# A change to a kernel

A Trainium2 kernel in raw Bass for eight cores. Each change is traced through the code before it is run; then its result is given, and at the end why.

## The inputs

From the reference program:

~~~python
kernel_name = 'mk_adaln_d1_jaxref_1024_08621f'
def setup_inputs(seed: int = 0):
    np.random.seed(seed)
    _w = jnp.asarray
    def _L0_attn_setup():
        import jax, jax.numpy as jnp
        import numpy as np
        B, L, D = (8, 4096, 1024)
        EPS = 1e-05
        key = jax.random.key(seed)
        ks = jax.random.split(key, 8)
        s = 0.02
        return {'x': jax.random.normal(ks[0], (B, L, D), dtype=jnp.float32), 'decay': jnp.full((D,), 0.9, dtype=jnp.float32), 'Wr': jax.random.normal(ks[1], (D, D), dtype=jnp.float32) * s, 'br': jnp.zeros((D,), dtype=jnp.float32), 'Wg': jax.random.normal(ks[2], (D, D), dtype=jnp.float32) * s, 'bg': jnp.zeros((D,), dtype=jnp.float32), 'Wo': jax.random.normal(ks[3], (D, D), dtype=jnp.float32) * s, 'bo': jnp.zeros((D,), dtype=jnp.float32), 'ln_w': jnp.ones((D,), dtype=jnp.float32), 'ln_b': jnp.zeros((D,), dtype=jnp.float32)}
    _L0_attn_in = _L0_attn_setup()
    def _L0_ffn_setup():
        import jax, jax.numpy as jnp
        import numpy as np
        BITS = 8
        LORA_RANK = 16
        LORA_ALPHA = 32
        SCALING = LORA_ALPHA / LORA_RANK
        def fake_quant_weight(w, bits=BITS):
            qmax = 2.0 ** (bits - 1) - 1
            scale = jnp.max(jnp.abs(w)) / qmax
            wq = jnp.clip(jnp.round(w / scale), -qmax - 1, qmax) * scale
            return w + jax.lax.stop_gradient(wq - w)
        def qat_lora_linear(x, W, b, A, B):
            Wq = fake_quant_weight(W)
            base = jnp.einsum('bsi,oi->bso', x, Wq) + b
            lora = jnp.einsum('bsr,or->bso', jnp.einsum('bsi,ri->bsr', x, A), B)
            return base + SCALING * lora
        key = jax.random.key(seed)
        ks = jax.random.split(key, 9)
        d, f = (1024, 4096)
        s_in = 1.0 / np.sqrt(d)
        s_ff = 1.0 / np.sqrt(f)
        return {'hidden_states': jax.random.normal(ks[0], (4, 2048, d), jnp.float32), 'W_fc': jax.random.normal(ks[1], (f, d), jnp.float32) * s_in, 'b_fc': jnp.zeros((f,), jnp.float32), 'A_fc': jax.random.normal(ks[2], (LORA_RANK, d), jnp.float32) * s_in, 'B_fc': jnp.zeros((f, LORA_RANK), jnp.float32), 'W_proj': jax.random.normal(ks[3], (d, f), jnp.float32) * s_ff, 'b_proj': jnp.zeros((d,), jnp.float32), 'A_proj': jax.random.normal(ks[4], (LORA_RANK, f), jnp.float32) * s_ff, 'B_proj': jnp.zeros((d, LORA_RANK), jnp.float32)}
    _L0_ffn_in = _L0_ffn_setup()
    _L0_c = _w((lambda *s: np.random.randn(*s).astype(np.float32) * 0.05)(16, 1024))
    _L0_wmod = _w((lambda *s: np.random.randn(*s).astype(np.float32) * 0.05)(1024, 6 * 1024) * (1024 ** -0.5))
    _d = {
        "L0_attn_x": _L0_attn_in["x"],
        "L0_attn_decay": _L0_attn_in["decay"],
        "L0_attn_Wr": _L0_attn_in["Wr"],
        "L0_attn_br": _L0_attn_in["br"],
        "L0_attn_Wg": _L0_attn_in["Wg"],
        "L0_attn_bg": _L0_attn_in["bg"],
        "L0_attn_Wo": _L0_attn_in["Wo"],
        "L0_attn_bo": _L0_attn_in["bo"],
        "L0_attn_ln_w": _L0_attn_in["ln_w"],
        "L0_attn_ln_b": _L0_attn_in["ln_b"],
        "L0_ffn_W_fc": _L0_ffn_in["W_fc"],
        "L0_ffn_b_fc": _L0_ffn_in["b_fc"],
        "L0_ffn_A_fc": _L0_ffn_in["A_fc"],
        "L0_ffn_B_fc": _L0_ffn_in["B_fc"],
        "L0_ffn_W_proj": _L0_ffn_in["W_proj"],
        "L0_ffn_b_proj": _L0_ffn_in["b_proj"],
        "L0_ffn_A_proj": _L0_ffn_in["A_proj"],
        "L0_ffn_B_proj": _L0_ffn_in["B_proj"],
        "L0_c": _L0_c,
        "L0_wmod": _L0_wmod,
    }
    _x0 = _d["L0_attn_x"]
    _d["L0_attn_x"] = jax.random.normal(jax.random.fold_in(jax.random.key(seed), 1), (16, 2048, 1024), dtype=_x0.dtype)
    del _x0
    return _d
~~~

## The kernel

This version passes the check below. Parts that the changes do not touch are left out, as marked.

~~~python
import numpy as np
import concourse.bass as bass
import concourse.mybir as mybir
from concourse.bass_utils import run_bass_kernel_spmd
F32 = mybir.dt.float32
BF16 = mybir.dt.bfloat16
AF = mybir.ActivationFunctionType
ALU = mybir.AluOpType
AX = mybir.AxisListType
D = 1024
FF = 4096
NB = 2
L = 2048
KC = D // 128
FC = FF // 128
R = 16
EPS = 1e-5
RND = 12582912.0
NCH = L // 128
LAG = 2
NR = 6
WO_AT, LN2_AT, T2_AT, LF_AT, FC_AT = 4, 18, 30, 34, 36
LP_AT, PR_AT, OUT_AT = 69, 71, 104
LN_AT, TG_AT, Z_AT = 92, 106, 112
Q_AT = 10
def build_program():
    nc = bass.Bass("TRN2", target_bir_lowering=False)
    x_d = nc.dram_tensor("x", [NB, L, D], F32, kind="ExternalInput")
    c_d = nc.dram_tensor("cvec", [NB, D], F32, kind="ExternalInput")
    wmod_d = nc.dram_tensor("wmod", [D, 6 * D], F32, kind="ExternalInput")
    decay_d = nc.dram_tensor("decay", [D], F32, kind="ExternalInput")
    wr_d = nc.dram_tensor("Wr", [D, D], F32, kind="ExternalInput")
    br_d = nc.dram_tensor("br", [D], F32, kind="ExternalInput")
    wg_d = nc.dram_tensor("Wg", [D, D], F32, kind="ExternalInput")
    bg_d = nc.dram_tensor("bg", [D], F32, kind="ExternalInput")
    wo_d = nc.dram_tensor("Wo", [D, D], F32, kind="ExternalInput")
    bo_d = nc.dram_tensor("bo", [D], F32, kind="ExternalInput")
    lnw_d = nc.dram_tensor("ln_w", [D], F32, kind="ExternalInput")
    lnb_d = nc.dram_tensor("ln_b", [D], F32, kind="ExternalInput")
    wfc_d = nc.dram_tensor("W_fc", [FF, D], F32, kind="ExternalInput")
    bfc_d = nc.dram_tensor("b_fc", [FF], F32, kind="ExternalInput")
    afc_d = nc.dram_tensor("A_fc", [R, D], F32, kind="ExternalInput")
    Bfc_d = nc.dram_tensor("B_fc", [FF, R], F32, kind="ExternalInput")
    wpr_d = nc.dram_tensor("W_proj", [D, FF], F32, kind="ExternalInput")
    bpr_d = nc.dram_tensor("b_proj", [D], F32, kind="ExternalInput")
    apr_d = nc.dram_tensor("A_proj", [R, FF], F32, kind="ExternalInput")
    Bpr_d = nc.dram_tensor("B_proj", [D, R], F32, kind="ExternalInput")
    out_d = nc.dram_tensor("out", [NB, L, D], F32, kind="ExternalOutput")
    wqfc_h = nc.dram_tensor("wqfc_h", [FC, 128, D], BF16)
    wqpr_h = nc.dram_tensor("wqpr_h", [FC, 128, D], BF16)
    A = nc.alloc_sbuf_tensor
    wrT = A("wrT", [128, KC * D], BF16)
    wgT = A("wgT", [128, KC * D], BF16)
    woT = A("woT", [128, NB * KC * D], BF16)
    gb_rep = A("gb_rep", [128, NB * D], F32)
# ... lines 56 to 70 left out
    ps_sc = nc.alloc_psum_tensor("ps_sc", [128, 512], F32)
    ps_t = nc.alloc_psum_tensor("ps_t", [128, 512], F32)
    ps_f = nc.alloc_psum_tensor("ps_f", [128, 1024], F32)
    ps_p = nc.alloc_psum_tensor("ps_p", [128, 2048], F32)
    ps_tb = ps_t[:].bitcast(BF16)
    S = nc.alloc_semaphore
    DF, OM, BR, BG, LW, LB = 0, 8, 16, 24, 32, 40
    Z, ONE, RNDC = vecs[:, 48:49], vecs[:, 49:50], vecs[:, 50:51]
    NRND, IOT, EPSC = vecs[:, 51:52], vecs[:, 52:53], vecs[:, 53:54]
    MFC, IFC, MPR, IPR = (vecs[:, 54 + i:55 + i] for i in range(4))
    IFC2, IPR2 = vecs[:, 58:59], vecs[:, 59:60]
    cm_p0 = [nc.sbuf_tensor("woF", [128, KC * D], F32),
             nc.sbuf_tensor("wst", [128, 4 * D], F32),
             nc.sbuf_tensor("wmodf", [128, 4 * D], F32),
             nc.sbuf_tensor("mod_sb", [2, 6 * D], F32),
             nc.sbuf_tensor("brow", [64, D], F32),
             nc.sbuf_tensor("bo_keep", [128, D], F32),
             nc.sbuf_tensor("bp_keep", [128, D], F32),
             nc.sbuf_tensor("cT", [128, 2 * KC], F32),
             nc.sbuf_tensor("sel", [2, 256], F32),
             nc.sbuf_tensor("meanb", [128, 128], F32)]
# ... lines 92 to 104 left out
    WS = [(wg_d, wgT), (wr_d, wrT), (wo_d, woF)]
    MB = [ps_sc[0:2, :], ps_t[0:2, :], ps_f[0:2, 0:512], ps_f[0:2, 512:1024]]
    NVL = 10
# ... lines 108 to 126 left out
    def setup_gpsimd(gp):
        gp.wait_ge(s_one, 1)
        gp.iota(IOT, pattern=[[0, 1]], base=0, channel_multiplier=1, allow_small_or_imprecise_dtypes=True)
        gp.iota(id_f[:], pattern=[[1, 128]], base=0, channel_multiplier=0,
                allow_small_or_imprecise_dtypes=True).then_inc(s_iota, 1)
        for b in range(NB):
            gp.dma_start(cT[:, b * KC:(b + 1) * KC],
                         c_d.ap()[b:b + 1, :].rearrange("o (c p) -> p (o c)", p=128),
                         allow_slow_non_contiguous=True).then_inc(s_vld, 16)
        for q in range(3 * KC):
            if q >= 2:
# ... lines 138 to 142 left out
            if q == 1:
                for o, d in ((DF, decay_d), (BR, br_d), (BG, bg_d), (LW, lnw_d), (LB, lnb_d)):
                    gp.dma_start(vecs[:, o:o + 8], col(d), allow_slow_non_contiguous=True).then_inc(s_vld, 16)
                gp.dma_start(bfc_fm[:], col(bfc_d), allow_slow_non_contiguous=True).then_inc(s_vld, 16)
                gp.dma_start(brow[0:1, :], rowv(bo_d)).then_inc(s_vld, 16)
                gp.dma_start(brow[32:33, :], rowv(bpr_d)).then_inc(s_vld, 16)
# ... lines 149 to 245 left out
    def setup_scalar(sc):
# ... lines 247 to 262 left out
        sc.wait_ge(s_ltr, 1)
        sc.activation(afcT[:], ps_f[:, 0:KC * R], AF.Identity, bias=Z).then_inc(s_lev, 1)
        sc.wait_ge(s_ltr, 2)
        sc.activation(aprT[:], ps_f[:, 512:1024], AF.Identity, bias=Z).then_inc(s_lev, 1)
        for q in range(10):
            dst = bfcT[0:R, q * 512:(q + 1) * 512] if q < 8 else bprT[0:R, (q - 8) * 512:(q - 7) * 512]
            sc.wait_ge(s_ltr, q + 3)
            sc.activation(dst, ps_f[0:R, (q % 2) * 512:(q % 2 + 1) * 512], AF.Identity,
                          bias=vecs[0:R, 48:49]).then_inc(s_lev, 1)
    def setup_tensor(te):
# ... lines 273 to 296 left out
        for hh in range(2):
            o = ps_p[:, hh * 512:(hh + 1) * 512]
            for k in range(KC):
                te.matmul(o, lnbb[:, k * 128:(k + 1) * 128], woF[:, k * D + hh * 512:k * D + (hh + 1) * 512],
                          start=(k == 0), stop=False)
            te.matmul(o, ones1[0:1, :], brow[0:1, hh * 512:(hh + 1) * 512], start=False, stop=True)
        for hh in range(2):
            mm = te.matmul(ps_p[:, 1024 + hh * 512:1024 + (hh + 1) * 512], ones1[32:33, :],
                           brow[32:33, hh * 512:(hh + 1) * 512], start=True, stop=True)
            if hh == 1:
                mm.then_inc(s_bop, 1)
# ... lines 308 to 323 left out
        for b in range(NB):
# ... lines 325 to 328 left out
            for gi, off in enumerate((2 * D, 5 * D)):
                for hh in range(2):
                    mm = te.matmul(ps_p[:, gi * 1024 + hh * 512:gi * 1024 + (hh + 1) * 512],
                                   sel[:, b * 128:(b + 1) * 128],
                                   mod_sb[:, off + hh * 512:off + (hh + 1) * 512], start=True, stop=True)
                    if gi == 1 and hh == 1:
                        mm.then_inc(s_gar, 1)
        te.wait_ge(s_lld, 32)
        for k in range(KC):
            tr = te.transpose(ps_f[:, k * R:(k + 1) * R], wst[0:R, k * 128:(k + 1) * 128], id_f[0:R, 0:R])
            if k == KC - 1:
                tr.then_inc(s_ltr, 1)
        for j in range(FC):
            tr = te.transpose(ps_f[:, 512 + j * R:512 + (j + 1) * R], wst[32:32 + R, j * 128:(j + 1) * 128],
                              id_f[32:32 + R, 32:32 + R])
            if j == FC - 1:
                tr.then_inc(s_ltr, 1)
        te.wait_ge(s_bld, 16 * 40)
        for q in range(10):
            te.wait_ge(s_lev, q + 1)
            for jj in range(4):
                tr = te.transpose(ps_f[0:R, (q % 2) * 512 + jj * 128:(q % 2) * 512 + (jj + 1) * 128],
                                  lst_b[:, (4 * q + jj) * R:(4 * q + jj + 1) * R], id_f[:])
                if jj == 3:
# ... lines 353 to 361 left out
    UV, YH = 4096, 2048
# ... lines 363 to 390 left out
    s_gx, s_gs, s_gv, s_gd, s_gm, s_gn, s_gt, s_ge = (
        S("s_gx"), S("s_gs"), S("s_gv"), S("s_gd"), S("s_gm"), S("s_gn"), S("s_gt"), S("s_ge"))
    s_zmm, s_zev, s_uv = S("s_zmm"), S("s_zev"), S("s_uv")
    s_qml, s_qld, s_qout = ([S(f"{n}{i}") for i in range(2)] for n in ("s_qml", "s_qld", "s_qout"))
    s_wl = [S(f"s_wl{i}") for i in range(NR)]
# ... lines 396 to 402 left out
    s_lf, s_sf, s_lp, s_sp = S("s_lf"), S("s_sf"), S("s_lp"), S("s_sp")
    s_fmm, s_gelu, s_pmm, s_pev, s_oa, s_out = (
        S("s_fmm"), S("s_gelu"), S("s_pmm"), S("s_pev"), S("s_oa"), S("s_out"))
    def yi(k, b):
        return 8 * (k // 4) + 4 * b + k % 4
    def granules(po):
        f = lambda p: max(0, min(64, (p - Q_AT) * 64 // 88))
        return range(f(po), f(po + 1))
    def gran_src(g):
        if g < FC:
            return wfc_d.ap()[g * 128:(g + 1) * 128, :]
        r, qf = (g - FC) // 4, (g - FC) % 4
        return wpr_d.ap()[r * 128:(r + 1) * 128, qf * D:(qf + 1) * D]
    def gate_sync(sy, c):
        for b in range(NB):
            g = 2 * c + b
            if c:
                sy.wait_ge(s_gn, g - 1)
            if g:
                sy.wait_ge(s_gx, 16 * g)
            sy.dma_start(xg[:, b * D:(b + 1) * D],
                         x_d.ap()[b, c * 128:(c + 1) * 128, :]).then_inc(s_gx, 16)
    def out_x_sync(sy, c):
        for b in range(NB):
            g, o = 2 * c + b, (c % 2) * 2 + b
            if c >= 2:
                sy.wait_ge(s_out, 16 * (g - 3))
            if g:
                sy.wait_ge(s_xl, 16 * g)
            sy.dma_start(x1[:, o * D:(o + 1) * D],
                         x_d.ap()[b, c * 128:(c + 1) * 128, :]).then_inc(s_xl, 16)
    def store_sync(sy, c, b):
        g, o = 2 * c + b, (c % 2) * 2 + b
        sy.wait_ge(s_oa, 2 * (g + 1))
        if g:
            sy.wait_ge(s_out, 16 * g)
        sy.dma_start(out_d.ap()[b, c * 128:(c + 1) * 128, :], x1[:, o * D:(o + 1) * D]).then_inc(s_out, 16)
# ... lines 440 to 454 left out
    def max_sync(sy, g):
        if g >= 2:
            sy.wait_ge(s_red, 2 * (g - 1))
            sy.wait_ge(s_qml[g % 2], 16 * (g // 2))
        sy.dma_start(qload[:, (g % 2) * D:(g % 2 + 1) * D], gran_src(g)).then_inc(s_qml[g % 2], 16)
    def q_load_sync(sy, g):
        if g >= 2:
            sy.wait_ge(s_wq, g - 1)
            sy.wait_ge(s_qld[g % 2], 16 * (g // 2))
        else:
            sy.wait_ge(s_red, 128)
            sy.wait_ge(s_qml[g], 16 * 32)
        sy.dma_start(qload[:, (g % 2) * D:(g % 2 + 1) * D], gran_src(g)).then_inc(s_qld[g % 2], 16)
    def q_store_sync(sy, g):
        sy.wait_ge(s_qev, g + 1)
        if g >= 2:
            sy.wait_ge(s_qout[g % 2], 16 * (g // 2))
        src = qst[:, (g % 2) * D:(g % 2 + 1) * D]
        if g < FC:
            sy.dma_start(wqfc_h.ap()[g, :, :], src).then_inc(s_qout[g % 2], 16)
        else:
            r, qf = (g - FC) // 4, (g - FC) % 4
            sy.dma_start(wqpr_h.ap()[8 * qf:8 * (qf + 1), :, 128 * r:128 * (r + 1)].rearrange("j p c -> p j c"),
                         src.rearrange("p (j c) -> p j c", j=8)).then_inc(s_qout[g % 2], 16)
    def main_sync(sy):
        gate_sync(sy, 0)
        for w in range(NCH + LAG):
            c = w - LAG
            for po in range(128):
                if po == LN_AT and w + 1 < NCH:
                    gate_sync(sy, w + 1)
                if w == 0 and po == 0:
# ... lines 487 to 500 left out
                if po == 0:
                    out_x_sync(sy, c)
                if FC_AT - 6 <= po < FC_AT - 6 + 64:
                    ring_sync(sy, c, po - FC_AT + 6)
                if po == OUT_AT + 8:
                    store_sync(sy, c, 0)
                    store_sync(sy, c, 1)
        sy.wait_ge(s_out, 16 * 2 * NCH)
    def hist_gpsimd(gp, t):
        h0 = (t // 128 % 3) * YH + (t % 128) * 16
        gp.wait_ge(s_y, 2 * (t + 1))
        if t >= 384 and t % 128 == 0:
            gp.wait_ge(s_wo, 2 * (t // 128 - 2))
        gp.tensor_scalar(y_fm[:, h0:h0 + 16].rearrange("p (s x) -> p s x", s=2),
                         y_s[:, 64 * (t % 4):64 * (t % 4) + 64].rearrange("p (s x) -> p s x", s=2)[:, :, 17:32:2],
                         1.0, None, op0=ALU.mult).then_inc(s_hist, 1)
    def uv_gpsimd(gp, c, e):
        n = 8 * c + e
        uv3 = uv_st[:, (c % 2) * UV:(c % 2 + 1) * UV].rearrange("p (t x) -> p t x", x=32)
        cu = 16 * (e // 4) + 2 * (e % 4)
        gp.wait_ge(s_zev, n + 1)
        for b in range(NB):
            gp.tensor_scalar(uv3[:, :, cu + 8 * b], zt[:, (n % 2) * 256 + b * 128:(n % 2) * 256 + (b + 1) * 128],
# ... lines 524 to 531 left out
    def x_bias_gpsimd(gp, c, b):
        g, o = 2 * c + b, (c % 2) * 2 + b
        gp.wait_ge(s_xl, 16 * (g + 1))
        gp.tensor_tensor(x1[:, o * D:(o + 1) * D], x1[:, o * D:(o + 1) * D], bo_rep[:, b * D:(b + 1) * D],
                         op=ALU.add).then_inc(s_xa, 1)
    def x_bias2_gpsimd(gp, c, b):
        g, o = 2 * c + b, (c % 2) * 2 + b
        gp.wait_ge(s_an, g + 1)
        gp.tensor_tensor(x1[:, o * D:(o + 1) * D], x1[:, o * D:(o + 1) * D], bp_rep[:, b * D:(b + 1) * D],
                         op=ALU.add).then_inc(s_xb, 1)
    def out_add_gpsimd(gp, c, i):
        b, hh, o = i // 2, i % 2, (c % 2) * 2 + i // 2
        xs = x1[:, o * D + hh * 512:o * D + (hh + 1) * 512]
        gp.wait_ge(s_pev, 4 * c + i + 1)
        gp.wait_ge(s_xb, 2 * c + b + 1)
        gp.tensor_tensor(xs, xs, tmpo[:, (i % 2) * 512:(i % 2 + 1) * 512], op=ALU.add).then_inc(s_oa, 1)
    def main_gpsimd(gp):
        for e in range(KC):
            uv_gpsimd(gp, 0, e)
        for w in range(NCH + LAG):
            c = w - LAG
            for po in range(128):
                if w < NCH:
                    hist_gpsimd(gp, 128 * w + po)
                if Z_AT < po <= Z_AT + KC and w + 1 < NCH:
                    uv_gpsimd(gp, w + 1, po - Z_AT - 1)
                if c < 0:
                    continue
# ... lines 560 to 565 left out
    def var_vector(ve, st):
        ve.tensor_tensor(st[:, 2:11:8], st[:, 0:9:8], st[:, 0:9:8], op=ALU.mult)
        ve.drain()
        ve.tensor_tensor(st[:, 3:12:8], st[:, 1:10:8], st[:, 2:11:8], op=ALU.subtract)
    def rstd_vector(ve, st):
        ve.reciprocal(st[:, 4:13:8], st[:, 6:15:8])
        ve.drain()
        for b in range(NB):
            ve.tensor_scalar(st[:, 8 * b + 5:8 * b + 6], st[:, 8 * b:8 * b + 1], st[:, 8 * b + 4:8 * b + 5], -1.0,
                             op0=ALU.mult, op1=ALU.mult)
    def gate_var_vector(ve, c):
        ve.wait_ge(s_gs, 2 * c + 2)
        var_vector(ve, sg)
        ve.drain().then_inc(s_gv, 1)
    def gate_rstd_vector(ve, c):
        ve.wait_ge(s_gd, c + 1)
        rstd_vector(ve, sg)
        ve.drain().then_inc(s_gm, 1)
    def ln2_var_vector(ve, c):
        ve.wait_ge(s_as, 2 * c + 2)
        var_vector(ve, sa_)
        ve.drain().then_inc(s_av, 1)
    def ln2_rstd_vector(ve, c):
        ve.wait_ge(s_ad, c + 1)
        rstd_vector(ve, sa_)
        ve.drain().then_inc(s_am, 1)
    def y_var_vector(ve, c):
        var_vector(ve, sy_)
        ve.drain().then_inc(s_yv, 1)
    def y_rstd_vector(ve, c):
        ve.wait_ge(s_yd, c + 1)
        ve.reciprocal(sy_[:, 4:13:8], sy_[:, 6:15:8])
        ve.drain()
    def max_vector(ve, h):
        g, hh = h // 2, h % 2
        ve.wait_ge(s_qml[g % 2], 16 * (g // 2 + 1))
        ve.tensor_reduce(mx[:, 2:3], qload[:, (g % 2) * D + hh * 512:(g % 2) * D + (hh + 1) * 512], axis=AX.X,
                         op=ALU.max, apply_absolute_value=True)
        ve.drain()
        cl = 0 if g < FC else 1
        ve.tensor_tensor(mx[:, cl:cl + 1], mx[:, cl:cl + 1], mx[:, 2:3], op=ALU.max).then_inc(s_red, 1)
        ve.drain()
# ... lines 608 to 624 left out
    def round_vector(ve, g):
        iscale = IFC if g < FC else IPR
        q = qload[:, (g % 2) * D:(g % 2 + 1) * D]
        ve.wait_ge(s_qld[g % 2], 16 * (g // 2 + 1))
        ve.tensor_scalar(q, q, iscale, RND, op0=ALU.mult, op1=ALU.add).then_inc(s_qr, 1)
    def gram_vector(ve, c, b):
        o = 8 * b
        ve.wait_ge(s_wo, 2 * c + b + 1)
        ve.tensor_tensor(gjunk[:], ps_t[:, 0:128], id_f[:], op=ALU.mult)
        ve.tensor_scalar(sy_[:, o:o + 1], ps_t[:, 128:129], 1.0 / D, None, op0=ALU.mult)
        ve.drain()
        ve.tensor_reduce(sy_[:, o + 7:o + 8], gjunk[:], axis=AX.X, op=ALU.add).then_inc(s_gr, 1)
        ve.drain()
        ve.tensor_scalar(sy_[:, o + 1:o + 2], sy_[:, o + 7:o + 8], 1.0 / D, None, op0=ALU.mult)
        ve.drain()
    def att_vector(ve, c, i):
        b, hh, o = i // 2, i % 2, (c % 2) * 2 + i // 2
        xs = x1[:, o * D + hh * 512:o * D + (hh + 1) * 512]
        ve.wait_ge(s_xa, 2 * c + b + 1)
        ve.scalar_tensor_tensor(xs, ps_p[:, i * 512:(i + 1) * 512], sy_[:, 8 * b + 4:8 * b + 5], xs,
                                op0=ALU.mult, op1=ALU.add).then_inc(s_wev, 1)
    def out_vector(ve, c, i):
        b, hh = i // 2, i % 2
        ve.wait_ge(s_pmm, FC * (c + 1))
        if 4 * c + i >= 2:
            ve.wait_ge(s_oa, 4 * c + i - 1)
        ve.tensor_tensor(tmpo[:, (i % 2) * 512:(i % 2 + 1) * 512], ps_p[:, i * 512:(i + 1) * 512],
                         gb_rep[:, b * D + hh * 512:b * D + (hh + 1) * 512], op=ALU.mult).then_inc(s_pev, 1)
# ... lines 653 to 673 left out
    def main_vector(ve):
# ... lines 675 to 686 left out
        ve.drain().then_inc(s_y, 2)
        for w in range(NCH + LAG):
            c = w - LAG
            for po in range(128):
                if 0 < w < NCH or (w == 0 and po):
                    step_vector(ve, 128 * w + po)
                if po == LN_AT + 5 and w + 1 < NCH:
                    gate_var_vector(ve, w + 1)
                if po == LN_AT + 7 and w + 1 < NCH:
                    gate_rstd_vector(ve, w + 1)
                if w == 0:
# ... lines 698 to 706 left out
                if c < 0:
                    continue
                if po in (WO_AT + 4, WO_AT + 8):
                    gram_vector(ve, c, (po - WO_AT - 4) // 4)
                if po == WO_AT + 9:
                    y_var_vector(ve, c)
                if po == WO_AT + 11:
                    y_rstd_vector(ve, c)
                if WO_AT + 12 <= po < WO_AT + 16:
                    att_vector(ve, c, po - WO_AT - 12)
                if po == LN2_AT + 5:
                    ln2_var_vector(ve, c)
# ... lines 719 to 723 left out
    def sums_scalar(sc, src, st, b):
        sc.activation(junk[:], src, AF.Identity, bias=Z, scale=1.0 / D, accum_out=st[:, 8 * b:8 * b + 1])
        sc.drain()
        sc.activation(junk[:], src, AF.Square, bias=Z, scale=1.0 / 32.0,
                      accum_out=st[:, 8 * b + 1:8 * b + 2])
    def gate_sums_scalar(sc, c, b):
        sc.wait_ge(s_gx, 16 * (2 * c + b + 1))
        sums_scalar(sc, xg[:, b * D:(b + 1) * D], sg, b)
        sc.drain().then_inc(s_gs, 1)
    def gate_sd_scalar(sc, c):
        sc.wait_ge(s_gv, c + 1)
        sc.activation(sg[:, 6:15:8], sg[:, 3:12:8], AF.Sqrt, bias=EPSC).then_inc(s_gd, 1)
    def y_sd_scalar(sc, c):
        sc.wait_ge(s_yv, c + 1)
        sc.activation(sy_[:, 6:15:8], sy_[:, 3:12:8], AF.Sqrt, bias=EPSC).then_inc(s_yd, 1)
    def ln2_sd_scalar(sc, c):
        sc.wait_ge(s_av, c + 1)
        sc.activation(sa_[:, 6:15:8], sa_[:, 3:12:8], AF.Sqrt, bias=EPSC).then_inc(s_ad, 1)
    def gate_norm_scalar(sc, c, b):
        sc.wait_ge(s_gm, c + 1)
        if c:
            sc.wait_ge(s_gt, 2 * c + b - 1)
        sc.activation(tmg[:, b * D:(b + 1) * D], xg[:, b * D:(b + 1) * D], AF.Identity,
                      scale=sg[:, 8 * b + 4:8 * b + 5], bias=sg[:, 8 * b + 5:8 * b + 6]).then_inc(s_gn, 1)
    def gate_evac_scalar(sc, c, b):
        sc.wait_ge(s_gt, 2 * c + b + 1)
        if c:
            sc.wait_ge(s_zmm, KC * c)
            sc.wait_ge(s_uv, KC * c)
        for k in range(KC):
            ac = sc.activation(actG[:, k * 256 + b * 128:k * 256 + (b + 1) * 128], ps_tb[:, k * 128:(k + 1) * 128],
                               AF.Identity, scale=modc[:, 2 * k + b:2 * k + b + 1],
                               bias=modc[:, 16 + 2 * k + b:17 + 2 * k + b])
            if k == KC - 1:
                ac.then_inc(s_ge, 1)
    def gate_z_scalar(sc, c, e):
        n = 8 * c + e
        sc.wait_ge(s_zmm, n + 1)
        if n >= 2:
            sc.wait_ge(s_uv, n - 1)
        sc.activation(zt[:, (n % 2) * 256:(n % 2 + 1) * 256], ps_f[:, (e % 2) * 512:(e % 2) * 512 + 256],
                      AF.Sigmoid, bias=vecs[:, BG + e:BG + e + 1]).then_inc(s_zev, 1)
    def round_scalar(sc, g):
        sc.wait_ge(s_qr, g + 1)
        if g >= 2:
            sc.wait_ge(s_qtr, g - 1)
        sc.activation(qb[:, (g % 2) * D:(g % 2 + 1) * D], qload[:, (g % 2) * D:(g % 2 + 1) * D], AF.Identity,
                      bias=NRND).then_inc(s_wq, 1)
    def round_evac_scalar(sc, g):
        sc.wait_ge(s_qtr, g + 1)
        if g >= 2:
            sc.wait_ge(s_qout[g % 2], 16 * (g // 2))
        sc.activation(qst[:, (g % 2) * D:(g % 2 + 1) * D], ps_tb, AF.Identity, bias=Z).then_inc(s_qev, 1)
    def ln2_sums_scalar(sc, c, b):
        o = (c % 2) * 2 + b
        sc.wait_ge(s_wev, 4 * c + 2 * b + 2)
        sums_scalar(sc, x1[:, o * D:(o + 1) * D], sa_, b)
        sc.drain().then_inc(s_as, 1)
    def ln2_norm_scalar(sc, c, b):
        o = (c % 2) * 2 + b
        sc.wait_ge(s_am, c + 1)
        if c:
            sc.wait_ge(s_at, 2 * c + b - 1)
        sc.activation(tma[:, b * D:(b + 1) * D], x1[:, o * D:(o + 1) * D], AF.Identity,
                      scale=sa_[:, 8 * b + 4:8 * b + 5], bias=sa_[:, 8 * b + 5:8 * b + 6]).then_inc(s_an, 1)
    def ln2_evac_scalar(sc, c, b):
        sc.wait_ge(s_at, 2 * c + b + 1)
        if c:
            sc.wait_ge(s_fmm, FC * c)
        for k in range(KC):
            ac = sc.activation(actT[:, k * 256 + b * 128:k * 256 + (b + 1) * 128], ps_tb[:, k * 128:(k + 1) * 128],
                               AF.Identity, scale=modc[:, 32 + 2 * k + b:33 + 2 * k + b],
                               bias=modc[:, 48 + 2 * k + b:49 + 2 * k + b])
            if k == KC - 1:
                ac.then_inc(s_ae, 1)
    def lora_fc_scalar(sc, c):
        sc.wait_ge(s_lf, c + 1)
        if c:
            sc.wait_ge(s_fmm, FC * c)
        for q in range(4):
            ac = sc.activation(sfc[32 * q:32 * q + R, :], ps_t[32 * q:32 * q + R, 0:256], AF.Identity,
                               scale=vecs[32 * q:32 * q + R, 58:59], bias=vecs[32 * q:32 * q + R, 48:49])
            if q == 3:
                ac.then_inc(s_sf, 1)
    def lora_pr_scalar(sc, c):
        sc.wait_ge(s_lp, c + 1)
        if c:
            sc.wait_ge(s_pmm, FC * c)
        for q in range(4):
            ac = sc.activation(spr[32 * q:32 * q + R, :], ps_t[32 * q:32 * q + R, 0:256], AF.Identity,
                               scale=vecs[32 * q:32 * q + R, 59:60], bias=vecs[32 * q:32 * q + R, 48:49])
            if q == 3:
                ac.then_inc(s_sp, 1)
    def gelu_scalar(sc, c, j):
        sc.wait_ge(s_fmm, FC * c + j + 1)
        if j == 0:
            if c:
                sc.wait_ge(s_pmm, FC * c)
            else:
                sc.wait_ge(s_qout[0], 16 * 32)
                sc.wait_ge(s_qout[1], 16 * 32)
        sc.activation(h3[:, j * 256:(j + 1) * 256], ps_f[:, (j % 2) * 512:(j % 2) * 512 + 256], AF.Gelu,
                      scale=MFC, bias=bfc_fm[:, j:j + 1]).then_inc(s_gelu, 1)
    def main_scalar(sc):
        for b in range(NB):
            gate_sums_scalar(sc, 0, b)
        gate_sd_scalar(sc, 0)
        for b in range(NB):
            gate_norm_scalar(sc, 0, b)
        for b in range(NB):
            gate_evac_scalar(sc, 0, b)
        for e in range(KC):
            gate_z_scalar(sc, 0, e)
        for w in range(NCH + LAG):
            c = w - LAG
            for po in range(128):
                if w == 1:
                    for g in granules(po - 3):
                        round_scalar(sc, g)
                    for g in granules(po - 5):
                        round_evac_scalar(sc, g)
                if w + 1 < NCH:
                    if po in (LN_AT + 1, LN_AT + 3):
                        gate_sums_scalar(sc, w + 1, (po - LN_AT - 1) // 2)
                    if po == LN_AT + 6:
                        gate_sd_scalar(sc, w + 1)
                    if po in (LN_AT + 8, LN_AT + 10):
                        gate_norm_scalar(sc, w + 1, (po - LN_AT - 8) // 2)
                    if po in (TG_AT, TG_AT + 2):
                        gate_evac_scalar(sc, w + 1, (po - TG_AT) // 2)
                    if Z_AT <= po < Z_AT + KC:
                        gate_z_scalar(sc, w + 1, po - Z_AT)
                if c < 0:
                    continue
                if po == WO_AT + 10:
                    y_sd_scalar(sc, c)
                if po in (LN2_AT, LN2_AT + 2):
                    ln2_sums_scalar(sc, c, (po - LN2_AT) // 2)
                if po == LN2_AT + 6:
                    ln2_sd_scalar(sc, c)
                if po in (LN2_AT + 8, LN2_AT + 10):
                    ln2_norm_scalar(sc, c, (po - LN2_AT - 8) // 2)
                if po in (T2_AT, T2_AT + 2):
                    ln2_evac_scalar(sc, c, (po - T2_AT) // 2)
                if po == LF_AT:
                    lora_fc_scalar(sc, c)
                if FC_AT <= po < FC_AT + FC:
                    gelu_scalar(sc, c, po - FC_AT)
                if po == LP_AT:
                    lora_pr_scalar(sc, c)
    def step_tensor(te, t):
        prev = 64 * ((t - 1) % 4)
        for k in range(KC):
            if k % 4 == 0:
                te.wait_ge(s_y, 2 * t - 1 + k // 4)
            yk = prev + 32 * (k // 4) + 16 + 2 * (k % 4) + 1
            for h in (1, 0):
                for j in range(4):
                    mm = te.matmul(ps_sc[32 * j:32 * j + 2 + 2 * h, 0:128],
                                   y_s[:, yk - 16 * h:yk + 9:8],
                                   wrT[:, k * D + 256 * j + 128 * h:k * D + 256 * j + 128 * (h + 1)],
                                   start=(k == 0 and h == 1), stop=(k == KC - 1 and h == 0),
                                   skip_group_check=True)
                    if k == KC - 1 and h == 0 and j == 3:
                        mm.then_inc(s_mm, 1)
    def gate_tr_tensor(te, c, b):
        te.wait_ge(s_gn, 2 * c + b + 1)
        if b:
            te.wait_ge(s_ge, 2 * c + 1)
        elif c > LAG:
            te.wait_ge(s_sp, c - LAG)
        elif c == 2:
            te.wait_ge(s_qev, 64)
        elif c:
            te.wait_ge(s_ge, 2 * c)
        for k in range(KC):
            tr = te.transpose(ps_tb[:, k * 128:(k + 1) * 128],
                              tmg[:, b * D + k * 128:b * D + (k + 1) * 128], id_b[:])
            if k == KC - 1:
                tr.then_inc(s_gt, 1)
    def gate_z_tensor(te, c, e):
        n = 8 * c + e
        if e == 0:
            te.wait_ge(s_ge, 2 * c + 2)
            if c > LAG:
                te.wait_ge(s_gelu, FC * (c - LAG))
        if n >= 2:
            te.wait_ge(s_zev, n - 1)
        for k in range(KC):
            mm = te.matmul(ps_f[:, (e % 2) * 512:(e % 2) * 512 + 256],
                           wgT[:, k * D + e * 128:k * D + (e + 1) * 128], actG[:, k * 256:(k + 1) * 256],
                           start=(k == 0), stop=(k == KC - 1))
            if k == KC - 1:
                mm.then_inc(s_zmm, 1)
    def scale_tensor(te):
        te.wait_ge(s_red, 128)
        te.wait_ge(s_ge, 4)
        te.transpose(ps_t[0:1, 0:128], mx[:, 0:1], id_f[:])
        te.transpose(ps_t[0:1, 128:256], mx[:, 1:2], id_f[:]).then_inc(s_qft, 1)
        te.wait_ge(s_qfv, 1)
        te.matmul(ps_t[:, 256:260], ones1[0:1, :], mx[0:1, 4:8], start=True, stop=True).then_inc(s_qfb, 1)
    def round_tensor(te, g):
        te.wait_ge(s_wq, g + 1)
        if g:
            te.wait_ge(s_qev, g)
        else:
            te.wait_ge(s_qbc, 1)
        for k in range(KC):
            tr = te.transpose(ps_tb[:, k * 128:(k + 1) * 128],
                              qb[:, (g % 2) * D + k * 128:(g % 2) * D + (k + 1) * 128], id_b[:])
            if k == KC - 1:
                tr.then_inc(s_qtr, 1)
    def wo_tensor(te, c, b, u):
        if u == 0:
            te.wait_ge(s_hist, 128 * (c + 1))
            if b:
                te.wait_ge(s_gr, 2 * c + 1)
            else:
                te.wait_ge(s_ge, 2 * min(c + LAG + 1, NCH))
                if c:
                    te.wait_ge(s_pev, 4 * c)
                    te.wait_ge(s_sp, c)
        for k in (2 * u, 2 * u + 1):
            h0 = (c % 3) * YH + yi(k, b)
            yk = y_fm[:, h0:h0 + 16 * 127 + 1:16]
            for hh in range(2):
                te.matmul(ps_p[:, (2 * b + hh) * 512:(2 * b + hh + 1) * 512], yk,
                          woT[:, (b * KC + k) * D + hh * 512:(b * KC + k) * D + (hh + 1) * 512],
                          start=(k == 0), stop=(k == KC - 1), skip_group_check=True)
            te.matmul(ps_t[:, 0:128], yk, yk, start=(k == 0), stop=False, skip_group_check=True)
            mm = te.matmul(ps_t[:, 128:129], yk, onesb[:, 0:1], start=False, stop=(k == KC - 1),
                           skip_group_check=True)
            if k == KC - 1:
                mm.then_inc(s_wo, 1)
    def ln2_tr_tensor(te, c, b):
        te.wait_ge(s_an, 2 * c + b + 1)
        if b:
            te.wait_ge(s_ae, 2 * c + 1)
        else:
            te.wait_ge(s_gr, 2 * c + 2)
        for k in range(KC):
            tr = te.transpose(ps_tb[:, k * 128:(k + 1) * 128],
                              tma[:, b * D + k * 128:b * D + (k + 1) * 128], id_b[:])
            if k == KC - 1:
                tr.then_inc(s_at, 1)
    def lora_fc_tensor(te, c):
        te.wait_ge(s_ae, 2 * c + 2)
        for k in range(KC):
            mm = te.matmul(ps_t[32 * (k % 4):32 * (k % 4) + R, 0:256], afcT[:, k * R:(k + 1) * R],
                           actT[:, k * 256:(k + 1) * 256], start=(k < 4), stop=(k >= 4))
            if k == KC - 1:
                mm.then_inc(s_lf, 1)
    def fc_tensor(te, c, j):
        n = 64 * c + j
        te.wait_ge(s_wl[n % NR], 16 * (n // NR + 1))
        if j == 0:
            te.wait_ge(s_sf, c + 1)
            te.wait_ge(s_zev, KC * min(c + LAG + 1, NCH))
        if FC * c + j >= 2:
            te.wait_ge(s_gelu, FC * c + j - 1)
        o = ps_f[:, (j % 2) * 512:(j % 2) * 512 + 256]
        for k in range(KC):
            te.matmul(o, wring[:, (n % NR) * D + k * 128:(n % NR) * D + (k + 1) * 128],
                      actT[:, k * 256:(k + 1) * 256], start=(k == 0), stop=False)
        te.matmul(o, bfcT[:, j * 128:(j + 1) * 128], sfc[:], start=False, stop=True).then_inc(s_fmm, 1)
    def lora_pr_tensor(te, c):
        te.wait_ge(s_gelu, FC * (c + 1))
        te.wait_ge(s_sf, c + 1)
        for j in range(FC):
            mm = te.matmul(ps_t[32 * (j % 4):32 * (j % 4) + R, 0:256], aprT[:, j * R:(j + 1) * R],
                           h3[:, j * 256:(j + 1) * 256], start=(j < 4), stop=(j >= FC - 4))
            if j == FC - 1:
                mm.then_inc(s_lp, 1)
    def proj_tensor(te, c, j):
        n = 64 * c + FC + j
        te.wait_ge(s_wl[n % NR], 16 * (n // NR + 1))
        if j == 0:
            te.wait_ge(s_wev, 4 * (c + 1))
            te.wait_ge(s_gelu, FC * (c + 1))
        if j == FC - 1:
            te.wait_ge(s_sp, c + 1)
        for b in range(NB):
            for hh in range(2):
                mm = te.matmul(ps_p[:, (2 * b + hh) * 512:(2 * b + hh + 1) * 512],
                               h3[:, j * 256 + b * 128:j * 256 + (b + 1) * 128],
                               wring[:, (n % NR) * D + hh * 512:(n % NR) * D + (hh + 1) * 512],
                               start=(j == 0), stop=False, skip_group_check=True)
        if j == FC - 1:
            for b in range(NB):
                for hh in range(2):
                    mm = te.matmul(ps_p[:, (2 * b + hh) * 512:(2 * b + hh + 1) * 512],
                                   spr[:, b * 128:(b + 1) * 128], bprT[:, hh * 512:(hh + 1) * 512],
                                   start=False, stop=True, skip_group_check=True)
        mm.then_inc(s_pmm, 1)
    def main_tensor(te):
        for b in range(NB):
            gate_tr_tensor(te, 0, b)
        for e in range(KC):
            gate_z_tensor(te, 0, e)
        for w in range(NCH + LAG):
            c = w - LAG
            for po in range(128):
                if 0 < w < NCH or (w == 0 and po):
                    step_tensor(te, 128 * w + po)
                if w == 1:
                    if po == 1:
                        scale_tensor(te)
                    for g in granules(po - 5):
                        round_tensor(te, g)
                if w + 1 < NCH:
                    if po in (TG_AT, TG_AT + 2):
                        gate_tr_tensor(te, w + 1, (po - TG_AT) // 2)
                    if Z_AT <= po < Z_AT + KC:
                        gate_z_tensor(te, w + 1, po - Z_AT)
                if c < 0:
                    continue
                if WO_AT <= po < WO_AT + 8:
                    wo_tensor(te, c, (po - WO_AT) // 4, (po - WO_AT) % 4)
                if po in (T2_AT, T2_AT + 2):
                    ln2_tr_tensor(te, c, (po - T2_AT) // 2)
                if po == LF_AT:
                    lora_fc_tensor(te, c)
                if FC_AT <= po < FC_AT + FC:
                    fc_tensor(te, c, po - FC_AT)
                if po == LP_AT:
                    lora_pr_tensor(te, c)
                if PR_AT <= po < PR_AT + FC:
                    proj_tensor(te, c, po - PR_AT)
    with nc.Block() as blk:
        blk.sync(main_sync)
        blk.gpsimd(main_gpsimd)
        blk.vector(main_vector)
        blk.scalar(main_scalar)
        blk.tensor(main_tensor)
    return nc
def _slice_inputs(inputs, core):
    b0 = NB * core
    m = {
        "x": np.ascontiguousarray(inputs["L0_attn_x"][b0:b0 + NB]),
        "cvec": np.ascontiguousarray(inputs["L0_c"][b0:b0 + NB]),
        "wmod": inputs["L0_wmod"],
        "decay": inputs["L0_attn_decay"],
        "Wr": inputs["L0_attn_Wr"], "br": inputs["L0_attn_br"],
        "Wg": inputs["L0_attn_Wg"], "bg": inputs["L0_attn_bg"],
        "Wo": inputs["L0_attn_Wo"], "bo": inputs["L0_attn_bo"],
        "ln_w": inputs["L0_attn_ln_w"], "ln_b": inputs["L0_attn_ln_b"],
        "W_fc": inputs["L0_ffn_W_fc"], "b_fc": inputs["L0_ffn_b_fc"],
        "A_fc": inputs["L0_ffn_A_fc"], "B_fc": inputs["L0_ffn_B_fc"],
        "W_proj": inputs["L0_ffn_W_proj"], "b_proj": inputs["L0_ffn_b_proj"],
        "A_proj": inputs["L0_ffn_A_proj"], "B_proj": inputs["L0_ffn_B_proj"],
    }
    return {k: np.ascontiguousarray(v) for k, v in m.items()}
def kernel(**inputs):
    nc = build_program()
    in_maps = [_slice_inputs(inputs, i) for i in range(8)]
    res = run_bass_kernel_spmd(nc, in_maps, core_ids=list(range(8)))
    return np.concatenate([np.asarray(r["out"]) for r in res.results], axis=0)
~~~

## The check

Each version is built for the chip and then run in the instruction-level simulator with its race detector on. The run must end, and the outputs must be finite and agree with the reference within bounds. A version can fail by a data race, a semaphore race, a deadlock, NaN or inf, wrong values, a read of memory that it has not written, or a refusal by the build. The simulator fills memory that was never written with NaN and refuses most reads of bytes that still belong to an earlier tile.

## Change 1, to the kernel above

~~~diff
--- before.py
+++ after.py
@@ -1015,6 +1015,19 @@
                                    spr[:, b * 128:(b + 1) * 128], bprT[:, hh * 512:(hh + 1) * 512],
                                    start=False, stop=True, skip_group_check=True)
         mm.then_inc(s_pmm, 1)
+    def spare_at(w, po):
+        if not 0 <= w < NCH:
+            return False
+        if w < LAG:
+            return 4 <= po < Z_AT - 1 or po >= Z_AT + KC + 2
+        return po < WO_AT or WO_AT + 8 <= po < T2_AT or LP_AT + 2 + FC <= po < TG_AT or po >= Z_AT + KC + 2
+    def spare_tensor(te, w):
+        te.wait_ge(s_zev, KC * (min(w + 1, NCH - 1)))
+        if w > LAG:
+            te.wait_ge(s_gelu, FC * (w - LAG))
+        for i in range(3):
+            te.matmul(ps_f[:, 512:1024], wgT[:, i * 128:(i + 1) * 128], wrT[:, i * 512:(i + 1) * 512],
+                      start=True, stop=True)
     def main_tensor(te):
         for b in range(NB):
             gate_tr_tensor(te, 0, b)
@@ -1025,6 +1038,8 @@
             for po in range(128):
                 if 0 < w < NCH or (w == 0 and po):
                     step_tensor(te, 128 * w + po)
+                if spare_at(w, po):
+                    spare_tensor(te, w)
                 if w == 1:
                     if po == 1:
                         scale_tensor(te)
~~~

### Trace

1. The diff, in order.
 - `spare_at(w, po)` is a Python predicate that selects positions for w in 0..15. For w 0 and 1 it selects po 4..110 and po 122..127. For w 2..15 it selects po 0..3, 12..29, 103..105 and 122..127 (`Z_AT + KC + 2` = 122, `LP_AT + 2 + FC` = 103).
 - `spare_tensor(te, w)` waits on `s_zev` and, for w > 2, on `s_gelu`. It then issues three matmuls into `ps_f[:, 512:1024]`, reading `wgT` and `wrT`. It increments nothing.
 - `main_tensor` calls it right after `step_tensor` at each selected po.

2. Operands. `wgT[:, i*128:(i+1)*128]` is [128,128] BF16, `wrT[:, i*512:(i+1)*512]` is [128,512] BF16, and the output is 512 F32 columns, which is 2 KiB. The widest column read is 1536 of 8192. `ps_f` is 4 KiB behind two 2 KiB PSUM tensors, so columns 512 to 1023 fill one bank. This matches the Trainium skill's PSUM rule that one matmul output fits a bank. The weights belong to setup, before this block, and `step_tensor` and `gate_z_tensor` already read them. The operands are legal.

3. Other users of this bank in the main block. `gate_z_tensor` writes `ps_f[:, (e % 2) * 512:...+256]` for odd e, and `gate_z_scalar` reads it and then does `.then_inc(s_zev, 1)`. `fc_tensor` writes it for odd j, and `gelu_scalar` reads it and increments `s_gelu`. No other printed main-block access names `ps_f`. Tensor writes against tensor writes stay in program order, and each following group opens with `start=(k == 0)`. The garbage is therefore overwritten where it is later used. The exposure is a spare write that meets a scalar read.

4. Could the waits hang? At w = 0 the threshold is 8·min(1,15) = 8. The eight `gate_z_scalar(sc, 0, e)` calls ahead of the loop supply it. At w = 1 it is 16, supplied by window 0's gate z for chunk 1. At w = 8 it is 72, from window 7, and `s_gelu` ≥ 32·6 = 192 is chunks 0..5, finished in window 7. At w = 15 it is 120, already below the 128 due by the end of window 14. All suppliers precede the wait in their streams, so the waits add no cycle.

5. Is a gelu reader exposed? At w = 8, c = 6. At po 0..29, `fc_tensor` for chunk 6 has not begun (FC_AT = 36), and `s_gelu` ≥ 192 covers all earlier gelus. At po 103 onward, chunk 6 gelus must be done, count 224. The spare's 192 does not cover that, but `lora_pr_tensor` at po 69 executed `te.wait_ge(s_gelu, FC * (c + 1))` on the same engine, which is 224. At w = 2, c = 0: no gelu precedes po 36, and po 69 waits for 32. This suspicion closes on `lora_pr_tensor`.

6. Are early gate z readers exposed? At w = 0, po 4..110, chunk 0 is the only z group issued, and `s_zev` ≥ 8 means all eight of its reads completed. At w = 8, po 0..3, 12..29 and 103..105, chunks 0..8 have been issued, which is 72 reads, and the threshold is 72. Closed. At w = 15 the threshold 120 leaves out chunk 15's eight reads, which other chains would have to cover. `fc_tensor` j == 0 of window 14 waited at po 36 for `KC * min(15, 16)` = 120, not 128. What `step_vector` waits on before it completes y of step 1919 is in lines left out, so po 0 of window 15 stays undecided here.

7. Are late gate z readers exposed? Take w = 0, po = 122. In between, the tensor engine ran `gate_z_tensor(te, 1, e)` at po 112..119. The last one is e = 7, n = 15, odd bank, columns 512 to 767. It waited only `te.wait_ge(s_zev, n - 1)` = 14, which covers reads n = 0..13, so e = 5 is done. The read for n = 15 is
 `sc.activation(zt[...], ps_f[:, (e % 2) * 512:...], AF.Sigmoid, ...).then_inc(s_zev, 1)`,
 after which `s_zev` reaches 16. The spare at po 122 waits for `KC * (min(w + 1, NCH - 1))` = 8, which has been met since before the loop. This wait does not order the write behind that read.

8. Can another tensor wait close it? Between po 119 and po 122 tensor has only `step_tensor`, which waits on `s_y` (2t − 1 and 2t), incremented by vector. Printed `main_scalar` has no per-step work, and outside tensor the only printed wait for `s_zev` is gpsimd's, so in the printed lines an order would pass from scalar through gpsimd to vector. The gpsimd stream runs `uv_gpsimd(gp, 1, 7)` at po 120 (po − Z_AT − 1 = 7), with `gp.wait_ge(s_zev, n + 1)` = 16. The next marker gpsimd gives after that is `hist_gpsimd` for t = 121.

9. How far does that chain reach? `step_tensor` at t = 122 needs `s_y` ≥ 244, meaning y of step 121. `hist_gpsimd(121)` itself waits `gp.wait_ge(s_y, 2 * (t + 1))` = 244, so vector cannot wait for hist 121 before completing y of step 121 without a hang. The strongest feasible history wait before y 121 is hist 120. It precedes `uv_gpsimd(gp, 1, 7)` in the gpsimd stream, where `if w < NCH: hist_gpsimd(...)` comes first in each po, so it carries at most uv e = 6, whose wait is `s_zev` ≥ 15, n = 14. `step_vector` is left out, but through its history wait no version of it reaches n = 15. With four `y_s` slots (`64 * (t % 4)`) the natural wait would be hist 117, weaker still.

10. Remaining routes. `s_uv` for n = 15 is raised by the same uv at po 120; vector would need it only for chunk 1's steps from t = 128. Requiring it inside step 121 or earlier would need hist 120 first, and part of `main_vector` at w == 0 is left out. The printed scalar waits for n = 15 are `s_zmm` ≥ 16 and `s_uv` ≥ 14. Neither holds tensor back. So the sigmoid read of columns 512 to 767 and the spare write of 512 to 1023 are unordered by every printed line.

11. Middle and last trip. At w = 8, po 122, the threshold is 72, while the read of n = 79 brings the count to 80; same gap. At w = 14 the threshold is 120 against 128 needed. At w = 15 no z group is issued. From po 126 a four-slot history wait would carry uv e = 7, so the gap is mainly po 122..125, in windows 0 to 14.

12. What the gap does. The Trainium skill's PSUM page says hardware neither arbitrates nor stalls a TensorE write against a ScalarE read in one bank and quadrant, and that address disjointness within the bank does not help. If the write lands first, the sigmoid reads garbage for e = 7. In practice the read probably finishes several steps earlier, so values may survive; the missing order does not depend on that timing.

13. Weighing. Operands, liveness and the gelu side close. The first fault met is in window 0 at po 122: the spare matmul writes the odd `ps_f` bank with `s_zev` ≥ 8 where 16 is needed. The forecast is a data race on that PSUM bank. The residual doubt is an ordering wait hidden in the left-out vector lines.

Verdict before the run: it fails with a data race (chance of passing: 6 in 100).

### Result

The version failed with a data race.

~~~text
PsumBankConflict: PSUM bank conflict (core 0): Activation READ(ps_f) and the earlier PE WRITE(ps_f) both use PSUM bank 3, partitions 0-31, and nothing orders them: the earlier instruction is PE instruction #8803 and engine Activation is only synchronized with PE instructions through #8541.
Prior Instruction I-44796 :  PE Matmult out=[dt.float32@ps_f_set+512:[[1024, 128], [1, 512]]] in=[dt.bfloat16@wrT_set+1024:[[8192, 128], [1, 512]], dt.bfloat16@wgT_set+256:[[8192, 128], [1, 128]]] start_tensor_calc=True stop_tensor_calc=True tile_size=(128, 128) tile_position=(0, 0) 
Current Instruction I-32914 : ACT Activation out=[dt.float32@zt_set+256:[[512, 128], [1, 256]]] in=[dt.float32@ps_f_set+512:[[1024, 128], [1, 256]], dt.float32@vecs_set+31:[[64, 128], [1, 1]], 1, 0] func=ActivationFunctionType.Sigmoid  update:S[s_zev]++1
~~~

## Trying a fix

Step 7 found it. `zt_set+256` and `vecs_set+31` mark the e = 7 sigmoid; #8803 is 262 matmuls past #8541, the third spare matmul at w = 0, po 123. Positions from Z_AT + KC must count chunk w + 1; the `NCH - 1` cap also leaves out chunk 15.

~~~diff
--- before.py
+++ after.py
@@ -1022,6 +1022,6 @@
             return 4 <= po < Z_AT - 1 or po >= Z_AT + KC + 2
         return po < WO_AT or WO_AT + 8 <= po < T2_AT or LP_AT + 2 + FC <= po < TG_AT or po >= Z_AT + KC + 2
-    def spare_tensor(te, w):
-        te.wait_ge(s_zev, KC * (min(w + 1, NCH - 1)))
+    def spare_tensor(te, w, po):
+        te.wait_ge(s_zev, KC * min(w + 1 + (po >= Z_AT + KC), NCH))
         if w > LAG:
             te.wait_ge(s_gelu, FC * (w - LAG))
@@ -1040,5 +1040,5 @@
                     step_tensor(te, 128 * w + po)
                 if spare_at(w, po):
-                    spare_tensor(te, w)
+                    spare_tensor(te, w, po)
                 if w == 1:
                     if po == 1:
~~~

The wait becomes 16 at w = 0, po 122, and 128 throughout w = 15, so each sigmoid issued so far has read its bank. The new risk is a cycle: sigmoid n = 15 needs `s_uv` of 14, which gpsimd gives at po 118 behind history of steps already issued. No later tensor work is needed. The `s_gelu` side was already covered. The left-out vector lines leave a small doubt. Chance of passing: 93 in 100.

The patched version passed the check.

The run confirms that the patched version passes, though it was not run on a chip. The patch cures the fault: the late wait rides on the bank's own reads, and it holds the tensor stream at the spare matmul until the last sigmoid issued so far has read the bank. The `NCH` cap was never run alone, so its part is not proven. The numbers bear out "at w = 0, po 123": the steps alone issue 64 matmuls each, so the same position in window 1 would lie past #16000. "The left-out vector lines leave a small doubt" rightly marks what the printed lines could not settle.

## Why change 1 failed

The rule that decides the case comes from the message and the Trainium skill's PSUM page: a TensorE write and a ScalarE read that share a bank and quadrant must be ordered. Before the change `gate_z_tensor` and `fc_tensor` gave that order by waiting on `s_zev` and `s_gelu` before writing the bank. By that page a chip can raise `PSUM_COLLISION` and return wrong data (not run).

The trace in hindsight. The forecast before the first run was right, and step 7 decided it. Steps 8 to 10 rest partly on the left-out `step_vector`; the result settles that no hidden wait closes the gap. Step 11's guessed range po 122 to 125 fits the reported position, po 123. Step 12's guess that "the read probably finishes several steps earlier" finds no support, since the message lists the PE write as the earlier access. The po 0 doubt about window 15 in step 6 is not settled by this message; the patched version waits there for 128.

To carry over. When extra matmuls write a shared PSUM bank at several positions of a loop, recompute the reader's semaphore count for each position: a threshold right at the start of the window is stale once a later group has been issued in that same window.
